# A change to a kernel

A Trainium2 kernel in Tile. Each change is traced through the code before it is run; then its result is given, and at the end why.

## The inputs

From the reference program:

~~~python
kernel_name = 'mk_gnn_preln_d1_gnn_r8_08bc4e'
_drawn_inputs = setup_inputs
def setup_inputs(seed: int=0):
    np.random.seed(seed)
    _w = jnp.asarray
    def _rec_inputs():
        import jax
        import jax.numpy as jnp
        _gk = jax.random.key(seed)
        x = -0.0003713 + 1 * jax.random.normal(jax.random.fold_in(_gk, 1), (12500, 128), jnp.float32)
        _s = jax.random.randint(jax.random.fold_in(_gk, 2), (200000,), 0, 12500, jnp.int32)
        _d = jax.random.randint(jax.random.fold_in(_gk, 3), (200000,), 0, 12500, jnp.int32)
        _loop = jnp.arange(12500, dtype=jnp.int32)
        src = jnp.concatenate([_s, _d, _loop])
        dst = jnp.concatenate([_d, _s, _loop])
        _o = jnp.argsort(dst, stable=True)
        src = src[_o]
        dst = dst[_o]
        edge_attr_48 = -4.21973e-05 + 0.999841 * jax.random.normal(jax.random.fold_in(_gk, 12), (412500, 48), jnp.float32)
        return (x, src, dst, edge_attr_48)
    x, src, dst, edge_attr_48 = _rec_inputs()
    def _L0_gnn_setup():
        import jax, jax.numpy as jnp
        import numpy as np
        N_NODES = 12500
        N_EDGES = 200000
        NODE_DIM = 128
        EDGE_DIM = 48
        GLOBAL_DIM = 64
        N_GRAPHS = 64
        HIDDEN = 256
        key = jax.random.key(seed)
        ks = jax.random.split(key, 9)
        nodes = jax.random.normal(ks[0], (N_NODES, NODE_DIM), dtype=jnp.float32)
        edges = jax.random.normal(ks[1], (N_EDGES, EDGE_DIM), dtype=jnp.float32)
        edge_index = jax.random.randint(ks[2], (2, N_EDGES), 0, N_NODES, dtype=jnp.int64)
        batch = jnp.sort(jax.random.randint(ks[3], (N_NODES,), 0, N_GRAPHS, dtype=jnp.int64))
        graph_globals = jax.random.normal(ks[4], (N_GRAPHS, GLOBAL_DIM), dtype=jnp.float32)
        in_dim = NODE_DIM + EDGE_DIM + GLOBAL_DIM
        s1 = 1.0 / np.sqrt(in_dim)
        s2 = 1.0 / np.sqrt(HIDDEN)
        W1 = jax.random.uniform(ks[5], (in_dim, HIDDEN), minval=-s1, maxval=s1, dtype=jnp.float32)
        b1 = jax.random.uniform(ks[6], (HIDDEN,), minval=-s1, maxval=s1, dtype=jnp.float32)
        W2 = jax.random.uniform(ks[7], (HIDDEN, NODE_DIM), minval=-s2, maxval=s2, dtype=jnp.float32)
        b2 = jax.random.uniform(ks[8], (NODE_DIM,), minval=-s2, maxval=s2, dtype=jnp.float32)
        return {'nodes': nodes, 'edges': edges, 'edge_index': edge_index, 'batch': batch, 'graph_globals': graph_globals, 'W1': W1, 'b1': b1, 'W2': W2, 'b2': b2}
    _L0_gnn_all = _L0_gnn_setup()
    _L0_gnn_in = {k: v for k, v in _L0_gnn_all.items() if k in ('graph_globals', 'W1', 'b1', 'W2', 'b2')}
    del _L0_gnn_all
    return {'x': x, 'src': src, 'dst': dst, 'edge_attr_48': edge_attr_48, 'L0_gnn_graph_globals': _L0_gnn_in['graph_globals'], 'L0_gnn_W1': _L0_gnn_in['W1'], 'L0_gnn_b1': _L0_gnn_in['b1'], 'L0_gnn_W2': _L0_gnn_in['W2'], 'L0_gnn_b2': _L0_gnn_in['b2']}
def setup_inputs(seed=0):
    import zlib
    import numpy as np
    out = dict(_drawn_inputs(seed))
    spreads = {}
    factors = {'L0_gnn_b1': 4.149}
    for name, (base, spread) in spreads.items():
        noise = np.random.default_rng([zlib.crc32(name.encode()), seed]).standard_normal(out[name].shape)
        drawn = base * np.exp(spread * noise) if base else spread * noise
        out[name] = jnp.asarray(drawn.astype(out[name].dtype))
    for name, factor in factors.items():
        out[name] = (out[name] * factor).astype(out[name].dtype)
    return out
~~~

## The kernel

This version passes the check below. Lines that stand in the diff are not repeated here, as marked.

~~~python
from contextlib import ExitStack
import concourse.bass as bass
import concourse.tile as tile
from concourse import mybir
from concourse.bass import ds
from concourse._compat import with_exitstack
F32 = mybir.dt.float32
I32 = mybir.dt.int32
AF = mybir.ActivationFunctionType
OP = mybir.AluOpType
AX = mybir.AxisListType
DVE = mybir.EngineType.DVE
PSUM = bass.MemoryType.PSUM
P = 128
EPS = 1e-5
@with_exitstack
def kernel_body(
    ctx: ExitStack,
    tc: tile.TileContext,
    x: bass.AP,
    dst: bass.AP,
    edge_attr: bass.AP,
    graph_globals: bass.AP,
    W1: bass.AP,
    b1: bass.AP,
    W2: bass.AP,
    b2: bass.AP,
    out: bass.AP,
):
    nc = tc.nc
    N, D = x.shape
    E, DE = edge_attr.shape
    G = graph_globals.shape[1]
    H = W1.shape[1]
    NH = H // P
    HI = 64
# ... lines 37 to 65 stand in the diff
        assert N % (4 * P) % 2 == 0 and N % (4 * P) <= 2 * P
        blocks.append((0, N % (4 * P) // 2, 2))
        n0 = N % (4 * P)
    while n0 < N:
        r = 4 if N - n0 > 4 * P else 2
# ... lines 71 to 94 stand in the diff
    w2 = const.tile([P, NH, D], F32)
    b1_sb = const.tile([P, NH], F32)
# ... lines 97 to 107 stand in the diff
        k = m - m % 16
# ... lines 109 to 211 stand in the diff
            xv = xt.rearrange("p r d -> p (r d)")[:, :r * D]
            for p0, p1 in by_rows(m):
                nc.sync.dma_start(xv[p0:p1], rows_of(x, a + p0 * r, p1 - p0, r))
            xs[j] = xt
# ... lines 216 to 222 stand in the diff
                nc.vector.bn_aggr(mv[:m, q, :], st[:m, q, :])
            scale[j] = st, mv
# ... lines 225 to 237 stand in the diff
        def plus_b2(j):
            a, m, r = blocks[j]
            xb = mp.tile([P, 4, D], F32, name="xb", bufs=4)
            nc.gpsimd.tensor_tensor(xb[:m, :r], xs[j][:m, :r], b2_sb[:m, None, :].to_broadcast([m, r, D]), OP.add)
            xbs[j] = xb
        def normal(j):
            a, m, r = blocks[j]
            xn = mp.tile([P, 4, D], F32, name="xn")
            for q in range(r):
                nc.scalar.activation(xn[:m, q], xs[j][:m, q], AF.Relu,
                                     bias=shift[j][:m, q:q + 1], scale=scale[j][:m, q:q + 1])
            ht[j] = xn
        def turn(j):
            a, m, r = blocks[j]
            pt = ps_t.tile([P, 512], F32, name="pt")
            for q in range(r):
                nc.tensor.transpose(pt[:, q * m:(q + 1) * m], ht[j][:m, q], ident[:m, :m])
            ht[j] = pt
        def keep(j):
            a, m, r = blocks[j]
            hT = mp.tile([P, 4 * P], F32, name="hT")
            nc.scalar.copy(hT[:, :m * r].rearrange("d (p r) -> d r p", r=r),
                           ht[j][:, :m * r].rearrange("d (r p) -> d r p", r=r))
            ht[j] = hT
        def bank(j, h):
            n = blocks[j][1] * blocks[j][2]
            small = n <= 256
            if h == 0 or not small:
                banks[j] = ps_h.tile([P, 512], F32, name="ph")
            return n, small, banks[j][:, 256 * h * small:256 * h * small + n]
        def first_h(j):
            for h in range(NH):
                n, small, ph = bank(j, h)
# ... lines 271 to 295 stand in the diff
            for h in range(NH):
                nc.scalar.activation(hids[j][:, h, :r, :m], hids.pop((j, h)).rearrange("h (p r) -> h r p", r=r),
# ... lines 298 to 317 stand in the diff
            nc.gpsimd.dma_start(w1a[HI:K2], W1[D:D + DE])
            nc.gpsimd.dma_start(w1u, W1[D + DE:D + DE + G])
            with nc.allow_non_contiguous_dma(reason="a few hundred numbers, once"):
                nc.gpsimd.dma_start(b1_sb, b1.rearrange("(a p) -> p a", p=P))
                nc.gpsimd.dma_start(u, graph_globals[0:1].rearrange("a g -> g a"))
# ... lines 323 to 473 stand in the diff
                           skip_runtime_bounds_check_because="clamped to 0..1 on the chip")
    with tc.If(isbad >= 1):
        WA = HI
        BA = 100
        assert N % BA == 0
        with tc.tile_pool(name="any", bufs=1) as ap, tc.tile_pool(
            name="ps_any", bufs=1, space=PSUM
        ) as pp:
            lo_row = ap.tile([1, NCH + 1], I32, name="lo_row")
            hi_row = ap.tile([1, NCH + 1], I32, name="hi_row")
            nc.gpsimd.memset(aggT, 0.0)
            def limits(df, rows, c0):
                sp = ap.tile([P, 2], F32, name="sp")
                nc.vector.tensor_reduce(sp[:rows, 0:1], df, AX.X, OP.min)
                nc.vector.tensor_reduce(sp[:rows, 1:2], df, AX.X, OP.max)
                nc.vector.tensor_scalar(sp[:rows], sp[:rows], 0.0, float(N - 1), OP.max, OP.min)
                for s, row in ((0, lo_row), (1, hi_row)):
                    pr = pp.tile([1, P], F32, name="pr")
                    nc.tensor.transpose(pr[:, :rows], sp[:rows, s:s + 1], ident[:rows, :rows])
                    nc.vector.tensor_copy(row[:, c0:c0 + rows], pr[:, :rows])
                return sp
            for c0 in range(0, NCH, P):
                rows = min(P, NCH - c0)
                di = ap.tile([P, CE], I32, name="di2")
                nc.sync.dma_start(di[:rows], dst[c0 * CE:(c0 + rows) * CE].rearrange("(c e) -> c e", e=CE))
                df = ap.tile([P, CE], F32, name="df2")
                nc.vector.tensor_copy(df[:rows], di[:rows])
                sp = limits(df[:rows], rows, c0)
                nc.vector.tensor_scalar(df[:rows], df[:rows], sp[:rows, 0:1], None, OP.subtract)
                dv = df.rearrange("c (p t) -> c t p", t=T)
                for t in range(T):
                    pt = pp.tile([P, P], F32, name="pt2")
                    nc.tensor.transpose(pt[:, :rows], dv[:rows, t, :], ident[:rows, :rows])
                    nc.scalar.copy(rel[:, c0:c0 + rows, t], pt[:, :rows])
            ta = NCH * CE
            d1 = ap.tile([1, TAIL], I32, name="d1")
            nc.sync.dma_start(d1, dst[None, ta:E])
            f1 = ap.tile([1, TAIL], F32, name="f1")
            nc.vector.tensor_copy(f1, d1)
            sp = limits(f1, 1, NCH)
            nc.vector.tensor_scalar(f1, f1, sp[0:1, 0:1], None, OP.subtract)
            for t in range(T):
                pt = pp.tile([P, P], F32, name="pt2")
                nc.tensor.transpose(pt[:TP, :1], f1.rearrange("c (p t) -> c t p", t=T)[:, t, :], ident[:1, :1])
                nc.scalar.copy(relt[:TP, t:t + 1], pt[:TP, :1])
            def windows(e, r_view, c, k):
                lo, hi = [nc.values_load(row[0:1, c], min_val=0, max_val=N - 1,
                                         skip_runtime_bounds_check_because="clamped to 0..N-1 on the chip")
                          for row in (lo_row, hi_row)]
                r = ap.tile([P, T], F32, name="r")
                nc.vector.tensor_scalar(r[:k], r_view, float(WA), None, OP.add)
                with tc.For_i(lo, hi + 1, WA) as at:
# ... lines 526 to 532 stand in the diff
                        nc.tensor.matmul(ps, e[:k, t * DE:(t + 1) * DE], oh[:k, t, :],
                                         start=(t == 0), stop=(t == T - 1))
                    to = aggT[:DE, ds(at + BEFORE, WA)]
                    nc.vector.tensor_tensor(to, to, ps, OP.add)
            with tc.For_i(0, NCH, 1) as c:
# ... lines 538 to 546 stand in the diff
                st = ap.tile([P, 6], F32, name="st2")
                mv = ap.tile([P, 2], F32, name="mv2")
                sc = ap.tile([P, 1], F32, name="sc2")
                sh = ap.tile([P, 1], F32, name="sh2")
                nc.vector.bn_stats(st[:BA], xt[:BA])
                nc.vector.bn_aggr(mv[:BA], st[:BA])
                nc.scalar.activation(sc[:BA], mv[:BA, 1:2], AF.Sqrt, bias=eps[:BA])
                nc.vector.reciprocal(sc[:BA], sc[:BA])
                nc.vector.scalar_tensor_tensor(sh[:BA], mv[:BA, 0:1], -1.0, sc[:BA], OP.mult, OP.mult)
                xn = ap.tile([P, D], F32, name="xn2")
                nc.scalar.activation(xn[:BA], xt[:BA], AF.Relu, bias=sh[:BA], scale=sc[:BA])
                pt = pp.tile([P, P], F32, name="pt2")
                nc.tensor.transpose(pt[:, :BA], xn[:BA], ident[:BA, :BA])
# ... lines 560 to 566 stand in the diff
                    nc.tensor.matmul(ph, w1h[:, h * P:(h + 1) * P], hT, start=True, stop=False)
                    nc.tensor.matmul(ph, w1a[:DE, h * P:(h + 1) * P], ag[:DE], start=False, stop=True)
                    nc.scalar.activation(hid[:, h], ph, AF.Relu, bias=bias[:, h:h + 1])
                po = pp.tile([P, D], F32, name="po2")
                for h in range(NH):
                    nc.tensor.matmul(po[:BA], hid[:, h], w2[:, h], start=(h == 0), stop=(h == NH - 1))
                ot = ap.tile([P, D], F32, name="ot2")
                nc.vector.tensor_tensor(ot[:BA], po[:BA], xt[:BA], OP.add)
                nc.vector.tensor_tensor(ot[:BA], ot[:BA], b2_sb[:BA], OP.add)
                nc.sync.dma_start(out[ds(a, BA)], ot[:BA])
_INS = ["x", "dst", "edge_attr_48", "L0_gnn_graph_globals", "L0_gnn_W1", "L0_gnn_b1", "L0_gnn_W2", "L0_gnn_b2"]
_OUTS = [((12500, 128), "float32")]
def kernel(**inputs):
    import numpy as _np
    import concourse.bacc as _bacc
    import concourse.tile as _tile
    from concourse import mybir as _mybir
    from concourse.bass_utils import run_bass_kernel_spmd as _run
    nc = _bacc.Bacc("TRN2", target_bir_lowering=False, num_devices=1)
    arrays, args = {}, []
    for name in _INS:
        a = _np.ascontiguousarray(inputs[name])
        arrays[f"in_{name}_dram"] = a
        args.append(nc.dram_tensor(f"in_{name}_dram", a.shape, _mybir.dt.from_np(a.dtype), kind="ExternalInput").ap())
    for i, (shape, dtype) in enumerate(_OUTS):
        dt = _mybir.dt.from_np(_np.dtype(dtype))
        args.append(nc.dram_tensor(f"out_{i}_dram", shape, dt, kind="ExternalOutput").ap())
    with _tile.TileContext(nc) as tc:
        kernel_body(tc, *args)
    r = _run(nc, [arrays], core_ids=[0])
    got = tuple(r.results[0][f"out_{i}_dram"] for i in range(len(_OUTS)))
    return got[0]
~~~

## The check

Each version is built for the chip and then run in the instruction-level simulator with its race detector on. The run must end, and the outputs must be finite and agree with the reference within bounds. A version can fail by a data race, a semaphore race, a deadlock, NaN or inf, wrong values, a read of memory that it has not written, or a refusal by the build. The simulator fills memory that was never written with NaN and refuses most reads of bytes that still belong to an earlier tile. Tile gives a tile its slot at its first write; tiles of one tag take their slots in the order in which the code first writes them, while other ready work may be reordered; a deadlock over slots is found when the kernel is built.

## Change 1, to the kernel above

~~~diff
--- before.py
+++ after.py
@@ -37,29 +37,31 @@
     K2 = HI + DE
     T = 6
     CE = P * T
-    CG = 3
-    GE = CG * CE
     W = 32
-    BEFORE, STEP = 40, 24
-    WG = STEP * (CG - 1) + W
+    CH = P // W
+    CS = 2 * CH
+    ES = CS * CE
+    BEFORE, SECOND, WP = 118, 102, 116
+    WG = SECOND + WP
     NCH = E // CE
-    NGF = NCH // CG
+    NSF = NCH // CS
     TAIL = E - NCH * CE
-    assert NCH % CG == 0 and TAIL % T == 0 and 0 < TAIL
+    NS = NSF + 1
+    assert NCH == NSF * CS + 1 and TAIL % T == 0 and 0 < TAIL
     TP = TAIL // T
-    NG = NGF + 1
     PER = 11
-    SPAN = GE * N * PER // E
+    SPAN = ES * N * PER // E
     EACH = -(-SPAN // PER)
-    NGP = -(-NG // PER) * PER
-    HALF = GE * N // (2 * E)
+    NSP = -(-NS // PER) * PER
+    HALF = (2 * CH + 1) * CE * N // (2 * E)
+    LAST = (2 * NCH - 1) * CE * N // (2 * E)
     SLACK = 47
-    def centre(g):
-        return SPAN * (g // PER) + EACH * (g % PER) + HALF
-    def low(g):
-        return max(0, min(N - 1, centre(g) - SLACK))
-    def high(g):
-        return max(0, min(N - 1, centre(g) + SLACK))
+    def centre(s):
+        return SPAN * (s // PER) + EACH * (s % PER) + HALF if s < NSF else LAST
+    def low(s):
+        return max(0, min(N - 1, centre(s) - SLACK))
+    def high(s):
+        return max(0, min(N - 1, centre(s) + SLACK))
     blocks = []
     n0 = 0
     if N % (4 * P):
@@ -71,24 +73,23 @@
         blocks.append((n0, P, r))
         n0 += r * P
     NBL = len(blocks)
-    NS = NG // 2
-    assert NG % 2 == 0
-    ready = [max(g for g in range(NG) if low(g) - BEFORE < a + m * r) // 2 for a, m, r in blocks]
-    parts = [(0, 30)]
+    ready = [max(s for s in range(NS) if low(s) - BEFORE < a + m * r) for a, m, r in blocks]
+    parts = [(0, 4 * CS)]
     while parts[-1][0] + parts[-1][1] < NCH:
         c0 = parts[-1][0] + parts[-1][1]
-        parts.append((c0, min(126, NCH - c0)))
+        parts.append((c0, min(P, NCH - c0)))
     const = ctx.enter_context(tc.tile_pool(name="const", bufs=1))
     rel = const.tile([P, NCH, T], F32)
     relt = const.tile([P, T], F32)
-    aggT = const.tile([DE, N + BEFORE + HI], F32)
-    at_i = const.tile([1, NGP], I32)
+    aggT = const.tile([HI + DE, N + WG], F32)
+    at_i = const.tile([1, NSP], I32)
     bad = const.tile([1, 1], I32)
     ident = const.tile([P, P], F32)
-    iota = const.tile([P, HI], F32)
-    ones = const.tile([P, 1], F32)
+    iota = const.tile([P, P], F32)
+    ones = const.tile([P, P], F32)
     eps = const.tile([P, 1], F32)
     over = const.tile([P, 1], F32)
+    overp = const.tile([P, 1], F32)
     w1h = const.tile([D, H], F32)
     w1a = const.tile([P, H], F32)
     w1u = const.tile([G, H], F32)
@@ -97,11 +98,11 @@
     u = const.tile([G, 1], F32)
     b2_sb = const.tile([P, D], F32)
     bias = const.tile([P, NH], F32)
-    def load_edges(e, c0, n):
+    def load_edges(e, c, n):
         nc.sync.dma_start(
-            e[:, :n], edge_attr[c0 * CE:(c0 + n) * CE].rearrange("(c p t) d -> p c (t d)", p=P, t=T))
+            e[:, :n], edge_attr[c * CE:(c + n) * CE].rearrange("(c p t) d -> p c (t d)", p=P, t=T))
     def load_tail(e):
-        nc.sync.dma_start(e[:TP, 0], edge_attr[NCH * CE:E].rearrange("(p t) d -> p (t d)", t=T))
+        nc.sync.dma_start(e[:TP], edge_attr[NCH * CE:E].rearrange("(p t) d -> p (t d)", t=T))
     def rows_of(ap, a, m, r):
         return ap[a:a + m * r].rearrange("(p r) d -> p (r d)", r=r)
     def by_rows(m):
@@ -109,103 +110,167 @@
         return [(0, k)] + ([(k, m)] if k < m else [])
     fast = ExitStack()
     with fast:
-        ep = fast.enter_context(tc.tile_pool(name="edges", bufs=14))
-        ohp = fast.enter_context(tc.tile_pool(name="oh", bufs=4))
+        ep = fast.enter_context(tc.tile_pool(name="edges", bufs=22))
+        ohp = fast.enter_context(tc.tile_pool(name="oh", bufs=3))
         dp = fast.enter_context(tc.tile_pool(name="dst", bufs=2))
         xp = fast.enter_context(tc.tile_pool(name="x", bufs=4))
         mp = fast.enter_context(tc.tile_pool(name="mlp", bufs=2))
-        ps_agg = fast.enter_context(tc.tile_pool(name="ps_agg", bufs=1, space=PSUM))
+        ps_agg = fast.enter_context(tc.tile_pool(name="ps_agg", bufs=2, space=PSUM))
+        ps_p = fast.enter_context(tc.tile_pool(name="ps_p", bufs=2, space=PSUM))
         ps_t = fast.enter_context(tc.tile_pool(name="ps_t", bufs=1, space=PSUM))
         ps_h = fast.enter_context(tc.tile_pool(name="ps_h", bufs=2, space=PSUM))
         ps_o = fast.enter_context(tc.tile_pool(name="ps_o", bufs=1, space=PSUM))
         one = fast.enter_context(tc.tile_pool(name="once", bufs=1))
-        NACC = 4
-        acc = [ps_agg.tile([P, 512], F32, name=f"ps{i}") for i in range(NACC)]
-        NCK = 2 * len(parts) + 2
+        NCK = 4 * len(parts) + 2
         chk = one.tile([P, NCK + 1], F32)
-        offrow = one.tile([1, 126], F32)
-        off = one.tile([126, 1], F32)
-        mids = one.tile([1, NGP], I32)
-        cen = one.tile([1, NGP], F32)
-        dev = one.tile([1, NGP], F32)
-        devc = one.tile([1, NGP], F32)
-        edges, onehots, xs, scale, shift, xbs, ht, hids, pos, outs = ({} for _ in range(10))
-        banks, dsts, reps = {}, {}, {}
+        cen = one.tile([1, NSP], F32)
+        dev = one.tile([1, NSP], F32)
+        devc = one.tile([1, NSP], F32)
+        pos = one.tile([P, NS, 2], F32)
+        wcol = one.tile([P, 2], F32)
+        wi = one.tile([P, 1], I32)
+        perm = one.tile([P, CH, P // CH], F32)
+        quarter = one.tile([P, CH], F32)
+        same_c = one.tile([P, CH, W], F32)
+        same_h = one.tile([P, P // CH], F32)
+        NSB = 3
+        sums = [one.tile([P, 2, P], F32, name=f"sums{i}") for i in range(NSB)]
+        edges, onehots, places, banks_s, banks_p = ({} for _ in range(5))
+        xs, scale, shift, xbs, ht, hids, pos_o, outs, banks, dsts = ({} for _ in range(10))
         def load_dst(i):
             c0, rows = parts[i]
-            di = dp.tile([126, CE], I32, name="di")
-            md = dp.tile([126, 1], I32, name="md")
-            with nc.allow_non_contiguous_dma(reason="one number a row"):
-                nc.sync.dma_start(
-                    md[:rows],
-                    dst[c0 * CE:(c0 + rows) * CE].rearrange("(g e) -> g e", e=GE)[:, GE // 2:GE // 2 + 1]
-                    .to_broadcast([rows // CG, CG]))
+            di = dp.tile([P, CE], I32, name="di")
             nc.sync.dma_start(di[:rows], dst[c0 * CE:(c0 + rows) * CE].rearrange("(c e) -> c e", e=CE))
-            dsts[i] = di, md
+            dsts[i] = di
         def shift_dst(i):
             c0, rows = parts[i]
-            di, md = dsts[i]
-            sub = dp.tile([126, 1], F32, name="sub")
-            nc.vector.tensor_tensor(sub[:rows], md[:rows], off[:rows], OP.add)
-            df = dp.tile([126, CE], F32, name="df")
+            di = dsts[i]
+            sub = dp.tile([P, 1], F32, name="sub")
+            mid = dp.tile([P, 1], F32, name="mid")
+            nc.vector.tensor_scalar(sub[:rows], di[:rows, CE // 2:CE // 2 + 1], float(-W // 2), None, OP.add)
+            df = dp.tile([P, CE], F32, name="df")
             nc.vector.tensor_scalar(df[:rows], di[:rows], sub[:rows], None, OP.subtract)
-            dsts[i] = df
+            nc.vector.tensor_scalar(mid[:rows], sub[:rows], float(W // 2), None, OP.add)
+            dsts[i] = df, mid
+        def middles(i):
+            c0, rows = parts[i]
+            n = rows // CS
+            s0 = c0 // CS
+            mid = dsts[i][1]
+            a = dp.tile([P, P // CH], F32, name="own")
+            nc.vector.tensor_scalar(a[:rows, :2 * n], same_h[:rows, :2 * n], mid[:rows], None, OP.mult)
+            b = dp.tile([P, P // CS, 2], F32, name="ref")
+            nc.vector.tensor_scalar(
+                b[:rows, :n], perm[:rows, 0].rearrange("k (s h) -> k s h", h=2)[:, :n, 1:2].to_broadcast([rows, n, 2]),
+                mid[:rows], -1.0, OP.mult, OP.mult)
+            pt = ps_t.tile([P, 512], F32, name="pt")
+            nc.tensor.matmul(pt[:, :2 * n], same_c[:rows].rearrange("k c w -> k (c w)"), a[:rows, :2 * n],
+                             start=True, stop=False, skip_group_check=True)
+            nc.tensor.matmul(pt[:, :2 * n], ones[:rows], b[:rows, :n].rearrange("k s h -> k (s h)"),
+                             start=False, stop=True, skip_group_check=True)
+            row = P
+            nc.tensor.matmul(pt[0:1, row:row + n], mid[:rows],
+                             perm[:rows, 0].rearrange("k (s h) -> k s h", h=2)[:, :n, 1], start=False, stop=True,
+                             skip_group_check=True)
+            m = n
+            if i == len(parts) - 1:
+                nc.tensor.matmul(pt[0:1, row + n:row + n + 1], mid[:rows], perm[:rows, 0, 2 * n:2 * n + 1],
+                                 start=False, stop=True, skip_group_check=True)
+                m = n + 1
+            nc.vector.tensor_tensor(pos[:, s0:s0 + n], pt[:, :2 * n].rearrange("p (s h) -> p s h", h=2),
+                                    wcol[:, None, :].to_broadcast([P, n, 2]), OP.add)
+            r = slice(s0, s0 + m)
+            mf = dp.tile([1, P], F32, name="mf")
+            nc.vector.tensor_tensor(dev[:, r], pt[0:1, row:row + m], cen[:, r], OP.subtract)
+            nc.vector.tensor_scalar(devc[:, r], dev[:, r], float(-SLACK), float(SLACK), OP.max, OP.min)
+            nc.vector.tensor_tensor(mf[:, :m], devc[:, r], cen[:, r], OP.add)
+            nc.vector.tensor_scalar(at_i[:, r], mf[:, :m], 0.0, float(N - 1), OP.max, OP.min)
         def spread_dst(i, h):
             c0, rows = parts[i]
-            dv = dsts[i].rearrange("c (p t) -> c t p", t=T)
-            pt = ps_t.tile([P, 512], F32, name="pt")
+            dv = dsts[i][0].rearrange("c (p t) -> c t p", t=T)
+            pool, name = (ps_o, "po") if h and not i else (ps_t, "pt")
+            pt = pool.tile([P, 512], F32, name=name)
             for t in range(3):
                 nc.tensor.transpose(pt[:, t * rows:(t + 1) * rows], dv[:rows, 3 * h + t, :], ident[:rows, :rows])
             nc.scalar.copy(
                 rel[:, c0:c0 + rows, 3 * h:3 * h + 3].rearrange("p c t -> p t c"),
                 pt[:, :3 * rows].rearrange("p (t c) -> p t c", t=3))
-        def outside(v, n, m, col):
+        def outside(v, n, m, col, most=over):
             sc = mp.tile([P, CE], F32, name="sc")
             nc.scalar.activation(sc[:n, :m], v, AF.Relu, scale=-1.0, accum_out=chk[:n, col:col + 1])
-            nc.scalar.activation(sc[:n, :m], v, AF.Relu, bias=over[:n], accum_out=chk[:n, col + 1:col + 2])
+            nc.scalar.activation(sc[:n, :m], v, AF.Relu, bias=most[:n], accum_out=chk[:n, col + 1:col + 2])
         def check_dst(i):
-            rows = parts[i][1]
-            outside(dsts[i][:rows], rows, CE, 2 * i)
-        def load(g):
-            e = ep.tile([P, CG, T * DE], F32, name="e")
-            if g < NGF:
-                load_edges(e, g * CG, CG)
+            c0, rows = parts[i]
+            outside(dsts[i][0][:rows], rows, CE, 4 * i)
+            n, s0 = rows // CS, c0 // CS
+            outside(pos[:, s0:s0 + n].rearrange("p s h -> p (s h)"), P, 2 * n, 4 * i + 2, overp)
+        def load(s):
+            es = []
+            for c in range(0, CS if s < NSF else 2, 2):
+                e = ep.tile([P, 2, T * DE], F32, name="e")
+                if s < NSF:
+                    load_edges(e, s * CS + c, 2)
+                else:
+                    load_edges(e, s * CS, 1)
+                    load_tail(e[:, 1])
+                es += [e[:, 0], e[:, 1]]
+            edges[s] = es
+        def onehot(s):
+            oh = ohp.tile([P, CS * T, W], F32, name="oh")
+            def compare(k, a, b, r):
+                nc.vector.tensor_tensor(
+                    oh[:k, a:b], iota[:k, None, :W].to_broadcast([k, b - a, W]),
+                    r[:, :, None].to_broadcast([k, b - a, W]), OP.is_equal)
+            def chunks(a, b):
+                compare(P, a * T, b * T, rel[:, s * CS + a:s * CS + b, :].rearrange("p c t -> p (c t)"))
+            if s == NSF:
+                chunks(0, 1)
+                compare(TP, T, 2 * T, relt[:TP])
+            elif s < 2:
+                chunks(0, CH)
+                chunks(CH, CS)
             else:
-                load_tail(e)
-            edges[g] = e
-        def onehot(s):
-            oh = ohp.tile([P, 2, CG * T, W], F32, name="oh")
-            n = 2 * CG if 2 * s + 1 < NGF else CG
-            def compare(to, k, m, r):
-                nc.vector.tensor_tensor(
-                    to, iota[:k, None, :W].to_broadcast([k, m, W]), r[:, :, None].to_broadcast([k, m, W]), OP.is_equal)
-            compare(oh.rearrange("p g n w -> p (g n) w")[:, :n * T], P, n * T,
-                    rel[:, 2 * s * CG:2 * s * CG + n, :].rearrange("p c t -> p (c t)"))
-            if n == CG:
-                compare(oh[:TP, 1, :T], TP, T, relt[:TP])
+                chunks(0, CS)
             onehots[s] = oh
         def aggregate(s):
-            es, oh, ps = (edges.pop(2 * s), edges.pop(2 * s + 1)), onehots.pop(s), acc[s % NACC]
-            for i in range(CG * T):
-                c, t = i // T, i % T
-                for h in range(2):
-                    if 2 * s + h < NGF:
-                        k, at, last = P, STEP * c, CG * T
-                    else:
-                        k, at, last = TP, STEP, T
-                    if i < last:
+            es, oh = edges.pop(s), onehots.pop(s)
+            ps = ps_agg.tile([P, 512], F32, name="ps")[:, :2 * DE].rearrange("p (h f) -> p h f", h=2)
+            banks_s[s] = ps
+            whole = s < NSF
+            for h in range(2) if whole else (1,):
+                for t in range(T):
+                    for q in range(CH) if whole else range(2):
+                        c = CH * h + q if whole else q
+                        k = P if whole or not q else TP
                         nc.tensor.matmul(
-                            ps[HI * h:HI * h + DE, at:at + W], es[h][:k, c, t * DE:(t + 1) * DE], oh[:k, h, i, :],
-                            start=(i == 0), stop=(i == last - 1), skip_group_check=True)
+                            ps[W * q:W * (q + 1), h], oh[:k, c * T + t], es[c][:k, t * DE:(t + 1) * DE],
+                            start=(t == 0 and (h == 0 or not whole)), stop=(t == T - 1), skip_group_check=True)
+        def keep_sums(s):
+            h = slice(0, 2) if s < NSF else slice(1, 2)
+            k = P if s < NSF else 2 * W
+            to = sums[s % NSB].rearrange("p h (u f) -> p h u f", u=2)[:k, h, :, :DE]
+            ps = banks_s.pop(s)
+            nc.scalar.copy(to, ps[:k, h, None, :].to_broadcast([k, h.stop - h.start, 2, DE]))
+        def place_columns(s):
+            po = ohp.tile([P, 2, WP], F32, name="place")
+            nc.vector.tensor_tensor(po, iota[:, None, :WP].to_broadcast([P, 2, WP]),
+                                    pos[:, s, :, None].to_broadcast([P, 2, WP]), OP.is_equal)
+            places[s] = po
+        def place(s):
+            banks_p[s] = pp = ps_p.tile([P, 512], F32, name="pp")
+            po = places.pop(s)
+            whole = s < NSF
+            k = P if whole else 2 * W
+            for h in range(2) if whole else (1,):
+                nc.tensor.matmul(pp[:HI + DE, SECOND * h:SECOND * h + WP], sums[s % NSB][:k, h, :HI + DE], po[:k, h],
+                                 start=(h == 0 or not whole), stop=(h == 1), skip_group_check=True)
         def add(s):
-            for h in range(2):
-                g = 2 * s + h
-                _, v = nc.values_load_multi_w_load_instructions(
-                    at_i[0:1, g:g + 1], engines=[DVE], min_val=low(g), max_val=high(g),
-                    skip_runtime_bounds_check_because="clamped to these on the chip")
-                a, w = (0, WG) if g < NGF else (STEP, W)
-                to = aggT[:DE, ds(v[0] + a, w)]
-                nc.vector.tensor_tensor(to, to, acc[s % NACC][HI * h:HI * h + DE, a:a + w], OP.add)
+            _, v = nc.values_load_multi_w_load_instructions(
+                at_i[0:1, s:s + 1], engines=[DVE], min_val=low(s), max_val=high(s),
+                skip_runtime_bounds_check_because="clamped to these on the chip")
+            a = 0 if s < NSF else SECOND
+            to = aggT[:, ds(v[0] + a, WG - a)]
+            nc.vector.tensor_tensor(to, to, banks_p.pop(s)[:HI + DE, a:WG], OP.add)
         def load_x(j):
             a, m, r = blocks[j]
             xt = xp.tile([P, 4, D], F32, name="xt")
@@ -216,7 +281,7 @@
         def stats(j):
             a, m, r = blocks[j]
             st = mp.tile([P, 4, 6], F32, name="st")
-            mv = mp.tile([P, 4, 2], F32, name="mv")
+            mv = mp.tile([P, 4, 2], F32, name="mv", bufs=3)
             for q in range(r):
                 nc.vector.bn_stats(st[:m, q, :], xs[j][:m, q, :])
             for q in range(r):
@@ -225,13 +290,13 @@
         def root(j):
             a, m, r = blocks[j]
             st, mv = scale[j]
-            sc = mp.tile([P, 4], F32, name="sc4")
+            sc = mp.tile([P, 4], F32, name="sc4", bufs=3)
             nc.scalar.activation(sc[:m, :r], mv[:m, :r, 1], AF.Sqrt, bias=eps[:m])
             scale[j] = sc, mv
         def factors(j):
             a, m, r = blocks[j]
             sc, mv = scale[j]
-            sh = mp.tile([P, 4], F32, name="sh4")
+            sh = mp.tile([P, 4], F32, name="sh4", bufs=3)
             nc.vector.reciprocal(sc[:m, :r], sc[:m, :r])
             nc.vector.scalar_tensor_tensor(sh[:m, :r], mv[:m, :r, 0], -1.0, sc[:m, :r], OP.mult, OP.mult)
             scale[j], shift[j] = sc, sh
@@ -271,25 +336,16 @@
                 nc.tensor.matmul(ph, w1h[:, h * P:(h + 1) * P], ht[j][:, :n], start=(h == 0 or not small),
                                  stop=False, skip_group_check=True)
                 hids[j, h] = ph
-        def repeat(j):
-            a, m, r = blocks[j]
-            rp = mp.tile([P, 4 * P], F32, name="rp")
-            nc.scalar.copy(rp[HI:K2, :m * r], aggT[:DE, BEFORE + a:BEFORE + a + m * r])
-            reps[j] = rp
         def first_a(j):
             a, m, r = blocks[j]
             n = m * r
-            two = j in reps
             for q in range(0, n, 256):
                 w = min(256, n - q)
                 for h in range(NH):
-                    if h and two:
-                        nc.tensor.matmul(hids[j, h][:, q:q + w], w1a[HI:K2, h * P:(h + 1) * P], reps[j][HI:K2, q:q + w],
-                                         start=False, stop=True, skip_group_check=True)
-                    else:
-                        c = BEFORE + a + q
-                        nc.tensor.matmul(hids[j, h][:, q:q + w], w1a[:DE, h * P:(h + 1) * P], aggT[:DE, c:c + w],
-                                         start=False, stop=True, skip_group_check=True)
+                    c = BEFORE + a + q
+                    k = slice(0, DE) if n <= 256 else slice(HI * h, HI * h + DE)
+                    nc.tensor.matmul(hids[j, h][:, q:q + w], w1a[k, h * P:(h + 1) * P], aggT[k, c:c + w],
+                                     start=False, stop=True, skip_group_check=True)
         def relu(j):
             a, m, r = blocks[j]
             hids[j] = mp.tile([P, NH, 4, P], F32, name="hid")
@@ -298,20 +354,20 @@
                                      AF.Relu, bias=bias[:, h:h + 1])
         def second(j):
             a, m, r = blocks[j]
-            pos[j] = ps_o.tile([P, 4, D], F32, name="po")
+            pos_o[j] = ps_o.tile([P, 512], F32, name="po").rearrange("p (r d) -> p r d", r=4)
             for q in range(r):
                 for h in range(NH):
-                    nc.tensor.matmul(pos[j][:m, q], hids[j][:, h, q, :m], w2[:, h], start=(h == 0), stop=(h == NH - 1))
+                    nc.tensor.matmul(pos_o[j][:m, q], hids[j][:, h, q, :m], w2[:, h], start=(h == 0), stop=(h == NH - 1))
         def result(j):
             a, m, r = blocks[j]
             ot = mp.tile([P, 4, D], F32, name="ot", bufs=3)
-            nc.vector.tensor_tensor(ot[:m, :r], pos[j][:m, :r], xbs[j][:m, :r], OP.add)
+            nc.vector.tensor_tensor(ot[:m, :r], pos_o[j][:m, :r], xbs[j][:m, :r], OP.add)
             outs[j] = ot
         def store(j):
             a, m, r = blocks[j]
             ov = outs[j].rearrange("p r d -> p (r d)")[:, :r * D]
             for p0, p1 in by_rows(m):
-                nc.sync.dma_start(rows_of(out, a + p0 * r, p1 - p0, r), ov[p0:p1])
+                nc.gpsimd.dma_start(rows_of(out, a + p0 * r, p1 - p0, r), ov[p0:p1])
         def load_weights():
             nc.gpsimd.dma_start(w1h, W1[0:D])
             nc.gpsimd.dma_start(w1a[0:DE], W1[D:D + DE])
@@ -323,151 +379,149 @@
             nc.gpsimd.dma_start(w2, W2.rearrange("(a p) d -> p a d", p=P))
             nc.gpsimd.dma_start(b2_sb, b2[None, :].to_broadcast([P, D]))
         def bias_of_globals():
-            pb = ps_o.tile([P, 4, D], F32, name="po")
-            pv = pb.rearrange("p r d -> p (r d)")
+            pv = ps_o.tile([P, 512], F32, name="po")
             for h in range(NH):
                 nc.tensor.matmul(pv[:, h:h + 1], w1u[:, h * P:(h + 1) * P], u, start=True, stop=True)
             nc.vector.tensor_tensor(bias, pv[:, :NH], b1_sb, OP.add)
-        def places():
-            mf = one.tile([1, NGP], F32)
-            nc.vector.tensor_copy(mf, mids)
-            nc.vector.tensor_tensor(dev, mf, cen, OP.subtract)
-            nc.vector.tensor_scalar(devc, dev, float(-SLACK), float(SLACK), OP.max, OP.min)
-            nc.vector.tensor_tensor(mf, devc, cen, OP.add)
-            nc.vector.tensor_scalar(at_i, mf, 0.0, float(N - 1), OP.max, OP.min)
         def deviation():
-            nc.vector.tensor_tensor(dev, dev, devc, OP.subtract)
-            nc.vector.tensor_tensor(devc, dev, dev, OP.mult)
-            nc.vector.tensor_reduce(chk[0:1, NCK:NCK + 1], devc[:, :NG], AX.X, OP.max)
+            nc.vector.tensor_tensor(dev[:, :NS], dev[:, :NS], devc[:, :NS], OP.subtract)
+            nc.vector.tensor_tensor(devc[:, :NS], dev[:, :NS], dev[:, :NS], OP.mult)
+            nc.vector.tensor_reduce(chk[0:1, NCK:NCK + 1], devc[:, :NS], AX.X, OP.max)
         def tail_dst():
             di = one.tile([P, T], I32)
             md = one.tile([P, 1], I32)
             ta = NCH * CE
+            at = ta - CE // 2
             with nc.allow_non_contiguous_dma(reason="84 numbers, once"):
                 nc.sync.dma_start(di[:TP], dst[ta:E].rearrange("(p t) -> p t", t=T))
-                nc.sync.dma_start(md[:TP], dst[None, ta + TAIL // 2:ta + TAIL // 2 + 1].to_broadcast([TP, 1]))
+                nc.sync.dma_start(md[:TP], dst[None, at:at + 1].to_broadcast([TP, 1]))
             sub = one.tile([P, 1], F32)
-            nc.vector.tensor_scalar(sub[:TP], md[:TP], float(STEP - BEFORE), None, OP.add)
+            nc.vector.tensor_scalar(sub[:TP], md[:TP], float(-W // 4), None, OP.add)
             nc.vector.tensor_scalar(relt[:TP], di[:TP], sub[:TP], None, OP.subtract)
-            outside(relt[:TP], TP, T, 2 * len(parts))
+            outside(relt[:TP], TP, T, 4 * len(parts))
+            nc.vector.tensor_copy(pos[:, NSF], wcol[:, 1:2].to_broadcast([P, 2]))
+            nc.vector.tensor_scalar(pos[W:2 * W, NSF], pos[W:2 * W, NSF], float(W // 4), None, OP.add)
         def verdict():
             worst = one.tile([P, 1], F32)
             nc.vector.tensor_reduce(worst, chk, AX.X, OP.max)
-            pw = ps_o.tile([P, 4, D], F32, name="po")
-            pv = pw.rearrange("p r d -> p (r d)")
-            nc.tensor.matmul(pv[0:1, :1], worst, ones, start=True, stop=True)
+            pv = ps_t.tile([P, 512], F32, name="pt")
+            nc.tensor.matmul(pv[0:1, :1], worst, ones[:, 0:1], start=True, stop=True)
             nc.vector.tensor_scalar(bad, pv[0:1, :1], 0.0, 1.0, OP.max, OP.min)
-        AHEAD = 10
+        AHEAD = 5
         EARLY = 2
+        LAG = 2
         with tc.manual_schedule():
             load_dst(0)
-            nc.gpsimd.memset(mids, 0)
-            with nc.allow_non_contiguous_dma(reason="a number a group, once"):
-                nc.scalar.dma_start(
-                    mids[:, :NGF],
-                    dst[:NGF * GE].rearrange("(a g e) -> a g e", a=1, e=GE)[:, :, GE // 2])
-                nc.scalar.dma_start(
-                    mids[:, NGF:NG], dst[None, NCH * CE + TAIL // 2:NCH * CE + TAIL // 2 + 1])
-            nc.gpsimd.iota(offrow, pattern=[[0, 42], [STEP, CG]], base=-BEFORE, channel_multiplier=0,
-                           allow_small_or_imprecise_dtypes=True)
-            nc.gpsimd.memset(ones, 1.0)
-            nc.gpsimd.memset(ident, 0.0)
+            nc.vector.memset(ident, 0.0)
+            nc.vector.memset(perm, 0.0)
+            nc.vector.memset(ones, 1.0)
             nc.gpsimd.affine_select(out=ident, in_=ident, compare_op=OP.not_equal, fill=1.0, base=0,
                                     pattern=[[-1, P]], channel_multiplier=1)
-            nc.gpsimd.iota(iota, pattern=[[1, HI]], base=0, channel_multiplier=0,
+            nc.gpsimd.iota(iota, pattern=[[1, P]], base=0, channel_multiplier=0,
                            allow_small_or_imprecise_dtypes=True)
-            nc.gpsimd.iota(cen, pattern=[[SPAN, NGP // PER], [EACH, PER]], base=HALF, channel_multiplier=0,
+            nc.gpsimd.affine_select(out=perm, in_=perm, compare_op=OP.not_equal, fill=1.0, base=0,
+                                    pattern=[[-1, CH], [-CH, P // CH]], channel_multiplier=1)
+            nc.gpsimd.iota(wi, pattern=[[0, 1]], base=0, channel_multiplier=1)
+            nc.gpsimd.iota(cen, pattern=[[SPAN, NSP // PER], [EACH, PER]], base=HALF, channel_multiplier=0,
                            allow_small_or_imprecise_dtypes=True)
+            nc.gpsimd.memset(cen[:, NSF:NS], float(LAST))
             ZN = 16
             zw = -(-aggT.shape[1] // ZN)
             def zero(i):
                 nc.gpsimd.memset(aggT[:, i * zw:min((i + 1) * zw, aggT.shape[1])], 0.0)
             zero(0)
-            nc.gpsimd.memset(eps, EPS)
-            nc.gpsimd.memset(over, float(1 - W))
-            nc.gpsimd.memset(chk, 0.0)
+            nc.vector.memset(eps, EPS)
+            nc.vector.memset(over, float(1 - W))
+            nc.vector.memset(overp, float(1 - WP))
+            nc.vector.memset(chk, 0.0)
+            for t in sums:
+                nc.vector.memset(t, 0.0)
             warm = one.tile([P, 1], F32)
             nc.scalar.activation(warm, eps, AF.Sqrt, bias=eps)
-            for ps in acc:
-                nc.vector.memset(ps[:, :WG], 0.0)
-            po = ps_o.tile([P, 4, D], F32, name="po")
-            pv = po.rearrange("p r d -> p (r d)")
-            nc.tensor.matmul(pv[:126, :1], offrow, ones[0:1], start=True, stop=True)
-            nc.vector.tensor_copy(off, pv[:126, :1])
-            for g in range(2):
-                load(g)
             shift_dst(0)
             spread_dst(0, 0)
             spread_dst(0, 1)
+            load(0)
             load_x(0)
+            load(1)
             load_dst(1)
-            for g in range(2, AHEAD):
-                load(g)
+            load(2)
+            load_x(1)
+            for s in range(3, AHEAD):
+                load(s)
             onehot(0)
-            places()
-            for g in range(1, EARLY):
-                onehot(g)
+            nc.vector.tensor_reduce(quarter, perm, AX.X, OP.add)
+            nc.vector.tensor_copy(same_c, quarter[:, :, None].to_broadcast([P, CH, W]))
+            nc.vector.tensor_reduce(same_h, perm.rearrange("k c a -> k a c"), AX.X, OP.add)
+            nc.vector.tensor_single_scalar(wi, wi, W - 1, OP.bitwise_and)
+            nc.vector.tensor_scalar(wcol[:, 0:1], wi, float(SECOND), None, OP.add)
+            nc.vector.tensor_copy(wcol[:, 1:2], wi)
+            onehot(1)
             load_weights()
-            check_dst(0)
             todo = {}
-            def at_step(g, f, *a):
-                todo.setdefault(g, []).append((f, a))
-            start = [r + 2 for r in ready]
-            start[0] += 2
-            at_step(start[0] - 1, bias_of_globals)
-            at_step(2, deviation)
+            def at(s, f, *a):
+                todo.setdefault(s, []).append((f, a))
+            start = [r + LAG + 1 for r in ready]
+            start[0] += 1
+            at(start[0] - 1, bias_of_globals)
+            at(1, middles, 0)
+            at(1, check_dst, 0)
             for i in range(1, len(parts)):
-                need = parts[i][0] // (2 * CG)
-                s0 = max(1, need - 7)
+                need = parts[i][0] // CS
+                s0 = max(1, need - 5)
                 if i > 1:
-                    at_step(max(1, need - 15), load_dst, i)
-                at_step(s0, shift_dst, i)
-                at_step(s0 + 1, spread_dst, i, 0)
-                at_step(s0 + 1, spread_dst, i, 1)
-                at_step(s0 + 2, check_dst, i)
-            at_step(NS - 20, tail_dst)
-            at_step(NS - 10, verdict)
+                    at(max(1, need - 9), load_dst, i)
+                at(s0, shift_dst, i)
+                at(s0, spread_dst, i, 0)
+                at(s0 + 1, spread_dst, i, 1)
+                at(s0 + 2, middles, i)
+                at(s0 + 3, check_dst, i)
+            at(NS - 4, deviation)
+            at(NS - 20, tail_dst)
+            at(NS - 3, verdict)
             for i in range(1, ZN):
-                at_step(max(1, (11 * i - 10) // 2), zero, i)
+                at(max(0, min(s for s in range(NS) if high(s) + WG > i * zw) - 2), zero, i)
             for j in range(NBL):
                 s = start[j]
                 last = NBL - j if j >= NBL - 2 else 0
-                n = max(0, s - 8) if not last else start[NBL - 3] - 5 + last % 2
-                if j:
-                    at_step(max(0, n - 4), load_x, j)
-                at_step(n, stats, j)
-                at_step(n + 1, root, j)
-                at_step(n + 1, factors, j)
-                at_step(n + 2, normal, j)
-                at_step(n + 2, plus_b2, j)
+                if last:
+                    s = start[NBL - 3] + 3 - last
+                if j > 1:
+                    at(s - 9, load_x, j)
+                at(s - (4 if j < 2 else 5), stats, j)
+                at(s - (3 if j < 2 else 4), root, j)
+                at(s - 3, factors, j)
+                at(s - 2, normal, j)
+                at(s - 3, plus_b2, j)
                 if not last:
-                    at_step(s - 1, turn, j)
-                    at_step(s - 1, keep, j)
-                    if blocks[j][2] == 4:
-                        at_step(s, repeat, j)
-                    at_step(s, first_h, j)
-                    at_step(s, first_a, j)
-                    at_step(s, relu, j)
-                    at_step(s + 1, second, j)
-                    at_step(s + 2, result, j)
-                    at_step(s + 3, store, j)
-            x1, x2 = NBL - 2, NBL - 1
-            for g, f, j in ((NS - 3, turn, x1), (NS - 3, keep, x1), (NS - 1, turn, x2), (NS - 1, keep, x2),
-                            (NS - 1, first_h, x1), (NS - 1, first_h, x2),
-                            (NS, first_a, x1), (NS, relu, x1), (NS + 1, first_a, x2), (NS + 1, relu, x2),
-                            (NS + 1, second, x1), (NS + 1, result, x1), (NS + 1, store, x1),
-                            (NS + 1, second, x2), (NS + 1, result, x2), (NS + 1, store, x2)):
-                at_step(g, f, j)
+                    at(s - 1, turn, j)
+                    at(s - 1, keep, j)
+                    at(s, first_h, j)
+                    at(s, first_a, j)
+                    at(s, relu, j)
+                    at(s + 1, second, j)
+                    at(s + 2, result, j)
+                    at(s + 2, store, j)
+            x1, x2, h = NBL - 2, NBL - 1, NS + LAG
+            for s, f, j in ((h - 3, turn, x1), (h - 3, keep, x1), (h - 3, turn, x2), (h - 3, keep, x2),
+                            (h - 2, first_h, x1), (h - 2, first_h, x2),
+                            (h - 1, first_a, x1), (h - 1, relu, x1), (h, first_a, x2), (h, relu, x2),
+                            (h, second, x1), (h, result, x1), (h, store, x1),
+                            (h, second, x2), (h, result, x2), (h, store, x2)):
+                at(s, f, j)
             for s in range(max(todo) + 1):
-                for g in (2 * s + AHEAD, 2 * s + AHEAD + 1):
-                    if g < NG:
-                        load(g)
+                if 0 <= s - LAG < NS:
+                    place(s - LAG)
+                    add(s - LAG)
+                if AHEAD <= s + AHEAD - 1 < NS:
+                    load(s + AHEAD - 1)
                 for f, a in todo.get(s, []):
                     f(*a)
                 if s < NS:
                     aggregate(s)
+                    keep_sums(s)
                 if 0 < s <= NS:
-                    add(s - 1)
+                    place_columns(s - 1)
                 if s + EARLY < NS:
                     onehot(s + EARLY)
     isbad = nc.values_load(bad[0:1, 0:1], min_val=0, max_val=1,
@@ -526,7 +580,7 @@
                     at = nc.s_assert_within(at, 0, N - 1, skip_runtime_bounds_check_because="at most hi")
                     nc.vector.tensor_scalar(r[:k], r[:k], float(-WA), None, OP.add)
                     oh = ap.tile([P, T, WA], F32, name="oh2")
-                    nc.vector.tensor_tensor(oh[:k], iota[:k, None, :].to_broadcast([k, T, WA]),
+                    nc.vector.tensor_tensor(oh[:k], iota[:k, None, :WA].to_broadcast([k, T, WA]),
                                             r[:k, :, None].to_broadcast([k, T, WA]), OP.is_equal)
                     ps = pp.tile([DE, WA], F32, name="ps2")
                     for t in range(T):
@@ -538,9 +592,9 @@
                 e = ap.tile([P, T * DE], F32, name="e2")
                 nc.sync.dma_start(e, edge_attr[ds(c * CE, CE)].rearrange("(p t) d -> p (t d)", t=T))
                 windows(e, rel[:, ds(c, 1), :].rearrange("p c t -> p (c t)"), ds(c, 1), P)
-            e = ap.tile([P, 1, T * DE], F32, name="e3")
+            e = ap.tile([P, T * DE], F32, name="e3")
             load_tail(e)
-            windows(e[:, 0], relt[:TP], slice(NCH, NCH + 1), TP)
+            windows(e, relt[:TP], slice(NCH, NCH + 1), TP)
             with tc.For_i(0, N, BA) as a:
                 xt = ap.tile([P, D], F32, name="xt2")
                 nc.sync.dma_start(xt[:BA], x[ds(a, BA)])
@@ -560,7 +614,7 @@
                 hT = ap.tile([P, BA], F32, name="hT2")
                 nc.scalar.copy(hT, pt[:, :BA])
                 ag = ap.tile([P, BA], F32, name="ag2")
-                nc.vector.tensor_copy(ag[:DE], aggT[:, ds(a + BEFORE, BA)])
+                nc.vector.tensor_copy(ag[:DE], aggT[:DE, ds(a + BEFORE, BA)])
                 hid = ap.tile([P, NH, BA], F32, name="hid2")
                 for h in range(NH):
                     ph = pp.tile([P, BA], F32, name="ph2")
~~~

### Trace

1. Hunks in order.
- Constants: CH=4, CS=8, ES=6144, BEFORE=118, SECOND=102, WP=116, WG=218.
- `ready`, `parts` now per superstep. `aggT` [112, N+WG], `iota` and `ones` [P,P], new `overp`.
- `load_tail` reshaped; `load_edges` only renames a parameter.
- Pools: edges 22, oh 3, ps_agg 2, new ps_p 2. New `pos`, `wcol`, `wi`, `perm`, `quarter`, `same_c`, `same_h`, `sums`.
- New `middles`, `keep_sums`, `place_columns`, `place`; `aggregate` and `add` rewritten; `spread_dst` borrows "po".
- `mv`, `sc4`, `sh4` bufs 3; `repeat` removed; `first_a` reads `aggT[64:112]`; `store` on gpsimd.
- `tail_dst`, `verdict`, schedule rewritten; slow path slices adjusted.

2. Counts. CE=768, NCH=412500//768=537, TAIL=84, TP=14, NSF=67, 67·8+1=537 meets the assert. NS=68, NSP=77. SPAN=6144·12500·11//412500=2048, EACH=187, HALF=9·768·12500//825000=104, LAST=12485. parts: (0,32),(32,128),(160,128),(288,128),(416,121). Blocks: (0,106,2), 23 blocks of 512 from 212 to 11988, x1=(11988,128,2), x2=(12244,128,2); NBL=26.

3. PSUM: ps 2, pp 2, pt 1, ph 2, po 1 gives 8 banks; "po" is [P,512] everywhere. It fits exactly.

4. SBUF per partition: rel 12888, aggT 12718·4=50872, other const about 6 KiB, edges 22·2304=50688, oh 3·6144 plus place 3·928 =21216, dst about 12.7 KiB, x 8192, mlp about 37 KiB, once about 6 KiB. The total is near 202 KiB, roughly 6 KiB under the 208 KiB usable.

5. Edge slots. Program order before the loop: load(0..4), 20 tiles. Loop s=0: `AHEAD <= 4` is false; aggregate(0) follows. s=1: load(5) writes tiles 20..23; 22 and 23 need tiles 0 and 1, freed by aggregate(0), already issued. s=2: load(6) needs 2..5, freed by aggregate(0) and (1). The sync DMAs aggregate needs (load_dst(0), load(0)) stand earlier. No cycle.

6. x slots (4) and the last blocks. ready: low(s)−118 = centre−165. Block 0 ends at 212: centres 104, 291, 478, so ready 1, start 5 after `+= 1`. Block 1 ends at 724: centre 852 at s=4, start 7. Block 2 ends at 1236: s=6, start 9, load_x(2) at step 0. Block 3 ends at 1748: s=9, start 12, load at 3. Block 4 ends at 2260: centre(12)=2339, start 15, load at 6, needing slot 0, freed by normal(0) at step 3. Block 23 ends at 11988: centre(64)=10240+1683+104=12027, centre(65)=12214, so start 67. x1 uses s=68, x2 s=69; load_x at 59, 60; block 23 loads at 58; block 22 (ends 11476, centre(61)=11466, centre(62)=11653, start 64) loads at 55; block 21 is normalised before 60? It ends at 10964; centre(59)=11092<11129, start 62, normal at 60. load_x(25) at step 60 takes block 21's slot. normal(21) needs factors at 59 and nothing on sync behind the load, so the sync queue stalls briefly and resumes.

7. hT (2 slots): keep(23) at 66, keep(x1), keep(x2) at h−3=67, first_h(23) at 67. In `todo[67]` block 23's entries were added first, so first_h(23) precedes keep(x2), which takes its slot. ph: block 23 takes two banks at 67, freed by relu(23) at 67; x1 and x2 take one each at 68. xn: normal 65, 66, 67, turn(23) at 66. xb (4): plus_b2(25) at 66 needs block 21's, result at 64. po: second(23) 68, result 69, second(x1) 70. Early on, spread_dst(0,1) frees po before bias at step 4. All close.

8. Is x1 complete? first_a(x1) at 69 reads nodes to 12243; add(67) is issued at the start of step 69, and writes from v+102−118 = v−16. x2 at 70. Both follow every add.

9. Written bits in `aggregate`. start=True at t=0,h=0 for each quadrant q. The Trainium skill, "PSUM — Partial Sum Buffer", states that first_mm clears the bank's bits only on the quadrants written, and a flagless matmul overwrites where the bit is clear. h=1 columns 48..95 overwrite at t=0, then add. For s=67, quadrants 0 and 1 start at t=0, and keep_sums reads only `[:64, 1]`. In `place`, h=0 writes columns 0..115 over four quadrants with start; h=1 adds on 102..115 and overwrites 116..217. All 218 columns `add` reads are written. `sums[:k,h,:112]` columns 48..63 are zero from the memset.

10. `middles`. perm[k,c,a]=1 where k=c+4a. same_c[k, 32c+w]=[k%4==c]; same_h[k,a]=[k//4==a]. The first matmul gives mid of chunk 4(2s+h)+c on partition group c; the second subtracts mid of chunk 8s+4 (perm[:,0,2s+1]). The row matmul at column 128 is flagless, finds clear bits on quadrant 0, and overwrites. Last part: rows 121, n=15, s0=52, perm[:,0,30] picks k=120, chunk 536, into at_i[67]. HALF corresponds to 4.5 chunks, the middle of chunk 4.

11. Column arithmetic. rel = dst − mid + 16 = w. h=0: column w+102+Δ at aggT[v+col], node = v+w+Δ−16 = mid_c−16+w. Correct. h=1: 102+w+Δ, the same. Range for h=0: Δ about −93±6 at c=0, so pos ≥ about 3; c=3 gives about 79+31=110 ≤ 115. Windows: 768 edges span about 23 nodes inside 32. Excursions raise `chk` and the slow path recomputes from a zeroed aggT.

12. Tail. `at = ta − 384` is the middle of chunk 536. The tail lies about 11..14 nodes above it; relt = dst−md+8, about 20..22. pos for partitions 32..63 is w+8, node = md−16+8+w = dst. Correct. `pos[:, NSF]` is written at step 48, read at 68.

13. First writes. middles(0) at step 1 comes from `todo` before place_columns(0) in step 1; add(0) at step 2. wcol, same_c and same_h precede. Part 1: need 4, s0=1; shift 1, spreads 1 and 2, onehot(4) at the end of step 2, middles 3, place_columns(4) at 5. Part 4: need 52, middles 49, check 50; deviation 64 reads dev[:68], all written. di and df have two slots: shift_dst(1) takes the second, part 2 at 15 follows check_dst(0). The mid columns `a[:rows,:2n]` and `b` are written before use.

14. Zeroing. zw=795. zero(i) is issued two steps before the first superstep reaching it, and add(s) runs at s+2. zero(1): high(3)+218=930>795, high(2)+218=743, so step 1. The final add reaches at most 12499+218=12717, within 12718. first_a reads only columns below those of adds still to be issued.

15. Row tiles in `first_a`. For n=512, h=0 uses rows 0..47 into one bank and h=1 rows 64..111 into another bank. For small blocks both use rows 0..47 in one bank. The preceding first_h matmul uses all 128 rows. No two row tiles share a bank at once. w1a[64:112] is loaded in load_weights.

16. Legality. `pos[W:2W]` starts at quadrant 1 with one input. `add` and `middles` read one PSUM input each. bitwise_and is int32 to int32. The scalar copy reads PSUM with a broadcast dim; the Trainium skill does not say more on it. gpsimd stores read SBUF only. `verdict`: worst·ones sums non-negative maxima.

17. Forecast. No certain fault follows. The riskiest new access is `place`'s overlapping flagless write, closed by `start=(h == 0 or not whole)` over four quadrants. Remaining exposure is SBUF margin and builder rules on the broadcast copy. A pass is expected.

Verdict before the run: it passes the check (chance of passing: 66 in 100).

### Result

The version passed the check.

## Why change 1 passed

A near version read memory that it had not written, or went out of bounds:

~~~text
RuntimeError: Attempt to read data for sbuf tensor dev_112 (id: 27) accessed memory that's partially uninitialized
~~~

From that version to this one:

~~~diff
--- before.py
+++ after.py
@@ -385,6 +385,6 @@
             nc.vector.tensor_tensor(bias, pv[:, :NH], b1_sb, OP.add)
         def deviation():
-            nc.vector.tensor_tensor(dev, dev, devc, OP.subtract)
-            nc.vector.tensor_tensor(devc, dev, dev, OP.mult)
+            nc.vector.tensor_tensor(dev[:, :NS], dev[:, :NS], devc[:, :NS], OP.subtract)
+            nc.vector.tensor_tensor(devc[:, :NS], dev[:, :NS], dev[:, :NS], OP.mult)
             nc.vector.tensor_reduce(chk[0:1, NCK:NCK + 1], devc[:, :NS], AX.X, OP.max)
         def tail_dst():
~~~

The exposed place is `deviation`. `dev` and `devc` are allocated `[1, NSP]`, with NSP = 77, but there are only NS = 68 supersteps.

In the kernel before the change, `places()` wrote both tiles whole, from `mids` (memset to 0) and `cen`, so the whole-tile read `tensor_tensor(dev, dev, devc, OP.subtract)` was covered. The change removes `places()`. The first writer is now `middles`, over `r = slice(s0, s0 + m)`: columns 0..3, 4..19, 20..35, 36..51 and 52..67, the last with `m = n + 1` = 16, issued at step 49, ahead of `deviation` at step 64. Columns 68..76 get no write.

The slices `dev[:, :NS]` and `devc[:, :NS]` keep the read inside those 68 columns. The near version kept the whole-tile operands, and its message names `dev_112` as "partially uninitialized". The message names no instruction; the reader is likely the subtract, the first whole-tile read. The rule comes from the message: every byte that such an `nc.vector` operand reads must have been written. The coverage comes from the code.

In both versions the reduce reads only `devc[:, :NS]`, so the nine stale columns would likely not reach `chk` on a chip (not run). The pass settles nothing about the chip.

The trace in hindsight. Step 13 decided it: "deviation 64 reads dev[:68], all written". Step 17 ranked `place` as riskiest; the near run points to `dev`.

Step 4 is false in one term: "dst about 12.7 KiB" recounts to 13840 bytes before padding, 13.5 KiB (`di`, `df` 12288; `mf` 1024; `own`, `ref` 512; `sub`, `mid` 16). The total near 202 KiB stands.

The result settles that the build accepts the space and the broadcast `nc.scalar.copy` from PSUM. Steps 11 and 12 rested on average node spacing; the pass does not show which path gave the output.

To carry over. When a whole-tile writer is replaced by slice writers on a tile padded beyond its used length (77 allocated, 68 written here), add up the written slices and compare them with the range of every remaining reader.
